# A change to a kernel

A Trainium2 kernel in raw Bass for eight cores. Each change is traced through the code before it is run; then its result is given, and at the end why.

## The inputs

From the reference program:

~~~python
kernel_name = 'mk_recurrent_d1_jaxref_4096_6a0637'
def setup_inputs(seed: int = 0):
    np.random.seed(seed)
    _w = jnp.asarray
    def _L0_attn_setup():
        import math
        import jax, jax.numpy as jnp
        import numpy as np
        B, T, E = (2, 2048, 4096)
        H, HKV = (32, 8)
        DH = E // H
        G = H // HKV
        ROPE_THETA = 500000.0
        ROPE_FACTOR = 32.0
        HI_FREQ_FACTOR = 4.0
        LO_FREQ_FACTOR = 1.0
        ORIG_CTX = 8192
        def _rope_cos_sin(t_len):
            inv_freq = 1.0 / ROPE_THETA ** (jnp.arange(0, DH, 2, dtype=jnp.float32) / DH)
            wavelen = 2.0 * math.pi / inv_freq
            cut_lo = ORIG_CTX / HI_FREQ_FACTOR
            cut_hi = ORIG_CTX / LO_FREQ_FACTOR
            inv_freq = jnp.where(wavelen > cut_hi, inv_freq / ROPE_FACTOR, inv_freq)
            smooth = (ORIG_CTX / wavelen - LO_FREQ_FACTOR) / (HI_FREQ_FACTOR - LO_FREQ_FACTOR)
            smoothed = (1.0 - smooth) * inv_freq / ROPE_FACTOR + smooth * inv_freq
            is_medium = ~(wavelen < cut_hi) & ~(wavelen > cut_lo)
            inv_freq = jnp.where(is_medium, smoothed, inv_freq)
            pos = jnp.arange(t_len, dtype=jnp.float32)
            freqs = pos[:, None] * inv_freq[None, :]
            emb = jnp.concatenate([freqs, freqs], axis=-1)
            return (jnp.cos(emb), jnp.sin(emb))
        def _rotate_half(x):
            x1, x2 = jnp.split(x, 2, axis=-1)
            return jnp.concatenate([-x2, x1], axis=-1)
        key = jax.random.key(seed)
        kx, kq, kk, kv, ko = jax.random.split(key, 5)
        w = lambda k, shape: jax.random.normal(k, shape, jnp.float32) * 0.02
        return {'x': jax.random.normal(kx, (B, T, E), jnp.float32), 'Wq': w(kq, (E, E)), 'Wk': w(kk, (HKV * DH, E)), 'Wv': w(kv, (HKV * DH, E)), 'Wo': w(ko, (E, E))}
    _L0_attn_in = _L0_attn_setup()
    def _L0_ffn_setup():
        import jax, jax.numpy as jnp
        import numpy as np
        ALPHA = 32
        R = 16
        SCALING = ALPHA / R
        key = jax.random.key(seed)
        k1, k2, k3, k4 = jax.random.split(key, 4)
        B_, S, D = (4, 2048, 4096)
        H, r, O = (8, R, 4096)
        x = jax.random.normal(k1, (B_, S, D), dtype=jnp.float32)
        A = jax.random.normal(k2, (H, r, D), dtype=jnp.float32) * 0.02
        Bm = jax.random.normal(k3, (H, O, r), dtype=jnp.float32) * 0.02
        Wr = jax.random.normal(k4, (H, D), dtype=jnp.float32) * 0.02
        br = jnp.zeros((H,), dtype=jnp.float32)
        return {'x': x, 'A': A, 'B': Bm, 'Wr': Wr, 'br': br}
    _L0_ffn_in = _L0_ffn_setup()
    _d = {
        "L0_attn_x": _L0_attn_in["x"],
        "L0_attn_Wq": _L0_attn_in["Wq"],
        "L0_attn_Wk": _L0_attn_in["Wk"],
        "L0_attn_Wv": _L0_attn_in["Wv"],
        "L0_attn_Wo": _L0_attn_in["Wo"],
        "L0_ffn_A": _L0_ffn_in["A"],
        "L0_ffn_B": _L0_ffn_in["B"],
        "L0_ffn_Wr": _L0_ffn_in["Wr"],
        "L0_ffn_br": _L0_ffn_in["br"],
    }
    _x0 = _d["L0_attn_x"]
    _d["L0_attn_x"] = jax.random.normal(jax.random.fold_in(jax.random.key(seed), 1), (8, 2048, 4096), dtype=_x0.dtype)
    del _x0
    return _d
~~~

## The kernel

This version passes the check below. Parts that the changes do not touch are left out, as marked.

~~~python
import math
import numpy as np
from contextlib import ExitStack
import concourse.bass as bass
import concourse.mybir as mybir
from concourse.bass_utils import run_bass_kernel_spmd
F32 = mybir.dt.float32
BF16 = mybir.dt.bfloat16
AF = mybir.ActivationFunctionType
ALU = mybir.AluOpType
AX = mybir.AxisListType
CSHIFT = 12.0
ISQ = 1.0 / math.sqrt(128.0)
LN_EPS = 1e-5
T, E, HKV, GQ = 2048, 4096, 8, 4
NEC = E // 128
TBL = T // 128
TCH = T // 512
NJ = T // 128
NS = HKV * GQ
LAG = 2
NXS = 8
AWN = 136
UNITS = [("v", 0, tb) for tb in range(TBL)]
UNITS += [("k", 0, tc) for tc in range(TCH)] + [("q", 0, tc) for tc in range(TCH)]
UNITS += [("v", 1, tb) for tb in range(TBL)]
U_V0, U_K0, U_Q0, U_V1 = 0, TBL, TBL + TCH, TBL + 2 * TCH
U_Q1 = 2 * TBL + 2 * TCH
N_DENSE = 1
UNITS += [("q", 1, tc) for tc in range(TCH)]
HEAD_UNITS = {0: list(range(U_Q1 + N_DENSE, U_Q1 + TCH))}
# ... lines 32 to 39 left out
NU = len(UNITS)
VST, ROPED, _r, _v = {}, {}, 0, [0, 0]
# ... lines 42 to 47 left out
SLICES = [("k", 0), ("q", 0), ("a", 0), ("q", 1)]
# ... lines 49 to 53 left out
SIDX = {s: i for i, s in enumerate(SLICES)}
UEND = {}
# ... lines 56 to 58 left out
def sl_pieces(s):
    return [(s[0], s[1], q) for q in range(5 if s[0] == "a" else 4)]
PIECES = sl_pieces(("k", 0)) + sl_pieces(("q", 0))
# ... lines 62 to 64 left out
N_A = len(PIECES)
HEAD_CASTS = {}
# ... lines 67 to 82 left out
        HEAD_CASTS[(_hg, _a)] = len(PIECES)
        PIECES.append(_x)
N_H = len(PIECES)
PIECES += [("b", 0, 2), ("b", 0, 3)]
N_B = len(PIECES)
for _eb in range(2, NEC):
    PIECES += sl_pieces(("o", _eb))
PIDX = {p: i for i, p in enumerate(PIECES)}
def p_slot(p):
    if p < N_A:
        return p % 2
    if p < N_H:
        return 0
    return p - N_H if p < N_B else PIECES[p][2]
# ... lines 97 to 103 left out
TILES = []
# ... lines 105 to 112 left out
NT = len(TILES)
PR, MK, LASTP, D_AT = [], [], {}, {}
# ... lines 115 to 124 left out
LAST_OF = {n: ck for ck, n in LASTP.items()}
H_FIRST = {}
for _n, (_hg, _kd, _tq, _f) in enumerate(TILES):
    if _kd == "A" and _tq == 0:
        H_FIRST[_hg] = _n
H_FIRST[NS] = NT
def place(n):
    hg = max(h for h in range(NS) if H_FIRST[h] <= n)
    return hg, n - H_FIRST[hg]
PLACE = [place(n) for n in range(NT)]
EXPR = {"A": (128, 1024), "B": (256, 640), "F": (0, 1024)}
def parts(kd, tq, f):
    if kd == "A":
        return [(4 * tq, 512, 512, 0), (4 * tq + 1, 128, 384, 128)]
    if kd == "B":
        return [(4 * tq + 2, 256, 256, 256), (4 * tq + 3, 512, 128, 384)]
    return [(2 * f, 0, 512, 0), (2 * f + 1, 512, 512, 0)]
FILL, U_SLOT = [], {}
# ... lines 143 to 151 left out
U_AT = {}
for _u, _n in U_SLOT.items():
    U_AT[_n] = _u
OUNITS = [(eb, tc) for eb in range(NEC) for tc in range(TCH)]
NO = len(OUNITS)
O_END = {eb: TCH * (eb + 1) for eb in range(NEC)}
NOF = 2
OFILL = [[] for _ in range(NT + LAG)]
# ... lines 160 to 163 left out
def build_nc():
    nc = bass.Bass("TRN2", target_bir_lowering=False)
    dtt = nc.dram_tensor
    x_tok = dtt("x_tok", [T, E], F32, kind="ExternalInput").ap()
# ... lines 168 to 183 left out
    with ExitStack() as ctx:
        BASE = (nc.sbuf_base + 31) // 32 * 32
        ST = BASE + 131072
        R = ST + 8192
        CN = R + 71680
        def at(name, off, cols, dt):
            return nc.alloc_sbuf_tensor_at(name, [128, cols], dt, offset=off)
        def sem(name):
            return ctx.enter_context(nc.semaphore(name))
# ... lines 193 to 197 left out
            (ST, ST + 4096, R + 59904, R + 64000, R, R + 4096, R + 8192, R + 12288))]
        xn = [at("xn%d" % i, R + 16896 + 2048 * i, 1024, BF16) for i in range(4)]
        wv = at("wv", R + 25088, 16384, BF16)
        cstage = at("cstage", R + 8192, 384, F32)
        kb = [at("kb0", R, T, BF16), at("kb1", R + 25088, T, BF16)]
        qb = [at("qb0", R + 4096, T, BF16), at("qb1", R + 29184, T, BF16)]
        wb = [at("wb0", R + 59904, NEC * AWN, BF16), at("wb1", R + 8192, NEC * AWN, BF16)]
        cosb = at("cosb", R + 16896, T, BF16)
        sinb = at("sinb", R + 20992, T, BF16)
        vb = [at("vb0", R + 33280, T, BF16), at("vb1", R + 37376, T, BF16)]
        pT = [at("pT%d" % i, R + 41472 + 2048 * i, 1024, BF16) for i in range(4)]
        sacc = [at("sacc0", R + 49664, 1024, F32), at("sacc1", ST + 4096, 1024, F32)]
        hi = at("hi", R + 53760, 512, BF16)
        lo = at("lo", R + 54784, 512, BF16)
        rd = at("rd", R + 55808, 512, F32)
        ev = [at("ev%d" % i, R + 57856 + 1024 * i, 512, BF16) for i in range(2)]
        t12 = at("t12", R + 68608, 512, BF16)
        ctst = [at("ctst%d" % i, R + 69632 + 1024 * i, 512, BF16) for i in range(2)]
        lowb = [at("lowb%d" % i, R + 69632 + 256 * i, 128, BF16) for i in range(4)]
        lowt = at("lowt", R + 25088, T, BF16)
        lows = at("lows", R + 33280, T, BF16)
        bcb = [at("bcb0", R, 2048, BF16), at("bcb1", R + 16896, 2048, BF16)]
        xr = [at("xr%d" % i, R + (4096, 6144, 20992, 23040)[i], 512, F32) for i in range(4)]
        gs = [at("gs%d" % i, R + 41472 + 2048 * i, 512, F32) for i in range(4)]
        ob = [at("ob%d" % i, R + 49664 + 2048 * i, 512, F32) for i in range(4)]
        idb = at("idb", CN, 128, BF16)
        cm2 = at("cm2", CN + 256, 256, BF16)
        ones = at("ones", CN + 768, 128, BF16)
        brr = at("brr", CN + 1024, 8, F32)
        sml = at("sml", CN + 1056, 16, F32)
# ... lines 228 to 232 left out
        C_EPS, C_SH, C_MV, C_LN, C_RS, C_NM = 0, 1, 2, 6, 8, 10
        S = [ctx.enter_context(nc.psum_tensor("S%d" % i, [128, 1024], F32)) for i in range(2)]
        P = [ctx.enter_context(nc.psum_tensor("P%d" % i, [128, 512], F32)) for i in range(2)]
        C = [ctx.enter_context(nc.psum_tensor("C%d" % i, [128, 512], F32)) for i in range(2)]
        Cb = [c.bitcast(BF16) for c in C]
        def sbank(k):
            return S[k // 2][:, (k % 2) * 512:(k % 2) * 512 + 512]
        def obank(u):
            return P[u % 6][:, :] if u % 6 < 2 else sbank(u % 6 - 2)
        c_ld, c_cast = sem("c_ld"), sem("c_cast")
        x_ld = [sem("x_ld%d" % i) for i in range(NXS)]
        st_d, mv_d = sem("st_d"), sem("mv_d")
        ln_d, rs_d, nm_d = sem("ln_d"), sem("rs_d"), sem("nm_d")
        nv, na = sem("nv"), sem("na")
        tr_mm, tr_ev = sem("tr_mm"), sem("tr_ev")
        wv_ld = [sem("wv_ld%d" % i) for i in range(8)]
        wv_c = sem("wv_c")
        w_ld = [sem("w_ld%d" % i) for i in range(4)]
        w_cast = sem("w_cast")
        pj_mm, pj_ev = sem("pj_mm"), sem("pj_ev")
        v_st = [sem("v_st0"), sem("v_st1")]
        v_ld = [sem("v_ld0"), sem("v_ld1")]
        rope_m, rope_d = sem("rope_m"), sem("rope_d")
        aw_mm = sem("aw_mm")
        rt_lg, rt_mx, rt_ex = sem("rt_lg"), sem("rt_mx"), sem("rt_ex")
        rt_rc, rt_sc, lb_d = sem("rt_rc"), sem("rt_sc"), sem("lb_d")
        lt_mm, lt_ev = sem("lt_mm"), sem("lt_ev")
        lw_st, lw_ld = sem("lw_st"), sem("lw_ld")
        sc_mm, act_d, mk_d = sem("sc_mm"), sem("act_d"), sem("mk_d")
        pv_mm = sem("pv_mm")
        sum_d, cb_d, h_d, hl_d = sem("sum_d"), sem("cb_d"), sem("h_d"), sem("hl_d")
        rd_d, cx_d = sem("rd_d"), sem("cx_d")
        ct_st = [sem("ct_st0"), sem("ct_st1")]
        b_ld = [sem("b_ld%d" % i) for i in range(TCH)]
        b2_ld = [sem("b2_ld%d" % i) for i in range(TCH)]
        g_mm, g_act = sem("g_mm"), sem("g_act")
        o_mm, o_mul, o_add = sem("o_mm"), sem("o_mul"), sem("o_add")
        xr_ld = [sem("xr_ld%d" % i) for i in range(4)]
        o_st = [sem("o_st%d" % i) for i in range(4)]
        def bigb(tb, c):
            o = (tb // 4) * NEC * 512 + c * 512 + (tb % 4) * 128
            return big[:, o:o + 128]
        def bigc(tc, c):
            o = tc * NEC * 512 + c * 512
            return big[:, o:o + 512]
        def pwidth(kind, q):
            return 256 if kind == "a" and q == 4 else 1024
        def psrc(p):
            kind, n, q = PIECES[p]
            cs = slice(q * 1024, q * 1024 + pwidth(kind, q))
            if kind == "a":
                return awr[:, cs]
            if kind == "b":
                return bcat[:, cs]
            if kind == "cos":
                return cosf[:, cs]
            if kind == "sin":
                return sinf[:, cs]
            return {"k": wk4, "q": wq4, "v": wv4, "o": wo4}[kind][n, :, cs]
        def pdst(p):
            kind, n, q = PIECES[p]
            cs = slice(q * 1024, q * 1024 + pwidth(kind, q))
            if kind == "v":
                return wv[:, cs]
            if kind == "b":
                return bcb[q // 2][:, q % 2 * 1024:q % 2 * 1024 + 1024]
            if kind == "cos":
                return cosb[:, cs]
            if kind == "sin":
                return sinb[:, cs]
            return wb[SIDX[(kind, n)] % 2][:, cs]
        blk = ctx.enter_context(nc.Block("main"))
        @blk.sync
        def _(sp):
            def load_x(xq):
                tb, qq = xq // 4, xq % 4
                if xq >= NXS:
                    otb, oqq = (xq - NXS) // 4, (xq - NXS) % 4
                    if oqq < 3:
                        sp.wait_ge(nv, 3 * otb + oqq + 1)
                    else:
                        sp.wait_ge(na, otb + 1)
                if xq == 6:
                    sp.wait_ge(c_cast, 2)
                sp.dma_start(out=xs[xq % NXS][:, :],
                             in_=x_tok[tb * 128:(tb + 1) * 128, qq * 1024:(qq + 1) * 1024]
                             ).then_inc(x_ld[xq % NXS], 16)
            def load_piece(p):
                s = p_slot(p)
                w = pwidth(PIECES[p][0], PIECES[p][2])
                if P_PREV[p] is not None:
                    sp.wait_ge(w_cast, P_PREV[p] + 1)
                sp.dma_start(out=st[s][:, 0:w], in_=psrc(p)).then_inc(w_ld[s], 16)
            sp.dma_start(out=cstage[:, 0:128], in_=identf[:, :]).then_inc(c_ld, 16)
            sp.dma_start(out=cstage[:, 128:384], in_=cmaskf[:, :]).then_inc(c_ld, 16)
            sp.dma_start(out=brr[:, :], in_=brh[:, :]).then_inc(c_ld, 16)
            for xq in range(NXS):
                load_x(xq)
            for i in range(8):
                sp.dma_start(out=wvst[:, i * 2048:(i + 1) * 2048],
                             in_=wv4[0, :, i * 2048:(i + 1) * 2048]).then_inc(wv_ld[i], 16)
            for xq in range(NXS, 4 * TBL):
                load_x(xq)
            sp.wait_ge(nv, 3 * 14 + 2)
            for p in range(N_A):
                load_piece(p)
            sp.wait_ge(pj_mm, U_V1 + TBL)
            sp.wait_ge(v_st[0], 16 * VST[U_V0 + 14])
            sp.wait_ge(v_st[1], 16 * VST[U_V0 + 15])
            sp.dma_start(out=vb[0][:, :], in_=vscr[0, :, :]).then_inc(v_ld[0], 16)
            load_piece(N_A)
            sp.wait_ge(lt_ev, TBL)
            sp.dma_start(out=lowd[:, :], in_=lowt[:, :]).then_inc(lw_st, 16)
            def load_last(tc):
                sp.wait_ge(ct_st[tc % 2], 16 * (2 * (NS - 1) + tc // 2 + 1))
                if tc == 0:
                    sp.wait_ge(pj_mm, NU)
                o = tc * NEC * 512 + (NS - 2) * 512
                sp.dma_start(out=big[:, o:o + 1024], in_=ctxs[tc, :, (NS - 2) * 512:NS * 512]
                             ).then_inc(b2_ld[tc], 16)
            for n in range(NT + 1):
                if n and TILES[n - 1][1] == "D":
                    hg, _, tq, _ = TILES[n - 1]
                    ck = 4 * hg + tq
                    sp.wait_ge(cx_d, ck + 1)
                    sp.dma_start(out=ctxs[tq, :, hg * 512:(hg + 1) * 512], in_=ctst[ck % 2][:, :]
                                 ).then_inc(ct_st[ck % 2], 16)
                    if hg == NS - 1:
                        if tq:
                            load_last(tq - 1)
                        if tq == 3:
                            load_last(3)
                if n == NT:
                    break
                ph, pi = PLACE[n]
                if (ph, pi) in HEAD_CASTS:
                    p = HEAD_CASTS[(ph, pi)] + 1
                    if p < N_H:
                        load_piece(p)
                if ph % GQ == 1 and pi == 5 and ph // GQ + 1 < HKV:
                    h = ph // GQ + 1
                    if h >= 2:
                        sp.wait_ge(pv_mm, PR[H_FIRST[GQ * (h - 1)]])
                    if h == 4:
                        sp.wait_ge(v_st[0], 16 * VST[U_V1 + 14])
                        sp.wait_ge(v_st[1], 16 * VST[U_V1 + 15])
                    sp.dma_start(out=vb[h % 2][:, :], in_=vscr[h, :, :]).then_inc(v_ld[h % 2], 16)
                if (ph, pi) == (NS - 3, 9):
# ... lines 381 to 383 left out
            def load_xr(u):
                eb, tc = OUNITS[u]
                if u >= 4:
                    sp.wait_ge(o_add, u - 3)
                sp.dma_start(out=xr[u % 4][:, :], in_=xT[eb * 128:(eb + 1) * 128, tc * 512:(tc + 1) * 512]
                             ).then_inc(xr_ld[u % 4], 16)
            def store_out(u):
                eb, tc = OUNITS[u]
                sp.wait_ge(o_add, u + 1)
                sp.dma_start(out=outT[eb * 128:(eb + 1) * 128, tc * 512:(tc + 1) * 512], in_=ob[u % 4][:, :]
                             ).then_inc(o_st[u % 4], 16)
            sp.wait_ge(rope_d, ROPED[NU - 1])
            sp.wait_ge(sc_mm, NT)
            for u in range(3):
                load_xr(u)
            load_piece(N_H)
            sp.wait_ge(hl_d, 4 * NS)
            load_piece(N_H + 1)
            for p in range(N_B, N_B + 4):
# ... lines 403 to 416 left out
        def _(pe):
            def transposes(tb, qq):
                k = 4 * tb + qq
                if qq < 3:
                    pe.wait_ge(nv, 3 * tb + qq + 1)
                else:
                    pe.wait_ge(na, tb + 1)
                if k >= 2:
                    pe.wait_ge(tr_ev, k - 1)
                for cc in range(8):
                    mm = pe.transpose(Cb[k % 2][:, cc * 128:(cc + 1) * 128],
                                      xn[qq][:, cc * 128:(cc + 1) * 128], idb[:])
                mm.then_inc(tr_mm)
            def v_part(u, qq):
                _, half, tb = UNITS[u]
                if qq == 0 and u >= 2:
                    pe.wait_ge(pj_ev, u - 1)
                for c in range(8 * qq, 8 * qq + 8):
                    if half == 0 and tb == 0 and c % 4 == 0:
                        pe.wait_ge(wv_c, c // 4 + 1)
                    if half == 1 and tb == 0 and c % 2 == 0:
                        pe.wait_ge(w_cast, PIDX[("v", 1, c // 2)] + 1)
                    mm = pe.matmul(P[u % 2][:, :], bigb(tb, c), wv[:, c * 512:(c + 1) * 512],
                                   start=(c == 0), stop=(c == NEC - 1))
                if qq == 3:
                    mm.then_inc(pj_mm)
            def qk_mm(u, c):
                kind, n, tc = UNITS[u]
                i = SIDX[(kind, n)]
                if c == 0:
                    pe.wait_ge(pj_ev, u - 1)
                if tc == 0 and c % 8 == 0:
                    pe.wait_ge(w_cast, PIDX[(kind, n, c // 8)] + 1)
                mm = pe.matmul(P[u % 2][:, :], wb[i % 2][:, c * 128:(c + 1) * 128], bigc(tc, c),
                               start=(c == 0), stop=(c == NEC - 1))
                if c == NEC - 1:
                    mm.then_inc(pj_mm)
            pe.wait_ge(c_cast, 2)
            for tb in range(TBL + 1):
                for qq in range(4):
# ... lines 457 to 459 left out
                    if tb < TBL:
                        transposes(tb, qq)
            for u in range(U_K0, U_V1):
                for c in range(NEC):
                    qk_mm(u, c)
# ... lines 465 to 467 left out
            def low_t(tb):
                pe.wait_ge(lb_d, tb + 1)
                if tb >= 2:
                    pe.wait_ge(lt_ev, tb - 1)
                pe.transpose(Cb[tb % 2][:, 0:128], lowb[tb % 4][:, :], idb[:]).then_inc(lt_mm)
            for tb in range(TBL):
                if tb >= 4:
                    pe.wait_ge(lb_d, tb - 3)
                for c in range(NEC):
                    if tb == 0:
                        pe.wait_ge(w_cast, PIDX[("a", 0, (c * AWN + AWN - 1) // 1024)] + 1)
                    mm = pe.matmul(sbank(tb % 4)[:, 0:AWN], bigb(tb, c), wb[0][:, c * AWN:(c + 1) * AWN],
                                   start=(c == 0), stop=(c == NEC - 1))
                mm.then_inc(aw_mm)
                if tb >= 3:
                    low_t(tb - 3)
            for u in range(U_Q1, U_Q1 + N_DENSE):
                for c in range(NEC):
                    qk_mm(u, c)
            for tb in range(TBL - 3, TBL):
                low_t(tb)
            def o_part(u, c):
                eb, tc = OUNITS[u]
                if c == 0:
                    if u < NOF:
                        pe.wait_ge(pj_ev, NU - 1 + u)
                    elif u < 6:
                        pe.wait_ge(act_d, NT)
                    else:
                        pe.wait_ge(o_mul, u - 5)
                if tc == 0 and c % 8 == 0:
                    pe.wait_ge(w_cast, PIDX[("o", eb, c // 8)] + 1)
                if eb == 0 and c == 0:
                    pe.wait_ge(b_ld[tc], 16)
                if eb == 0 and c == NS - 2:
                    pe.wait_ge(b2_ld[tc], 16)
                mm = pe.matmul(obank(u), wb[SIDX[("o", eb)] % 2][:, c * 128:(c + 1) * 128], bigc(tc, c),
                               start=(c == 0), stop=(c == NEC - 1))
                if c == NEC - 1:
                    mm.then_inc(o_mm)
            def scores(n):
                hg, kd, tq, f = TILES[n]
                h, ck = hg // GQ, 4 * hg + tq
                if n < 2:
                    pe.wait_ge(lb_d, TBL)
                else:
                    pe.wait_ge(act_d, n - 1)
                if kd == "D":
                    pe.wait_ge(hl_d, ck + 1)
                    pe.matmul(S[n % 2][:, 0:512], ones[:], hi[:, :], start=True, stop=False)
                    pe.matmul(S[n % 2][:, 0:512], ones[:], lo[:, :], start=False, stop=True
                              ).then_inc(sc_mm)
                else:
                    if kd == "A":
                        pe.wait_ge(rope_d, ROPED[UEND[("q", hg)] - TCH + tq])
                        pe.wait_ge(rope_d, ROPED[UEND[("k", h)] - TCH + tq])
                    for j, o, w, t0 in parts(kd, tq, f):
                        mm = pe.matmul(S[n % 2][:, o:o + w], kb[h % 2][:, j * 128:(j + 1) * 128],
                                       qb[hg % 2][:, tq * 512 + t0:tq * 512 + t0 + w],
                                       start=True, stop=True)
                    mm.then_inc(sc_mm)
            for n in range(NT + LAG):
                if n < NT - 1:
                    scores(n)
# ... lines 532 to 536 left out
                m = n - LAG
                if m >= 0 and TILES[m][1] != "D":
                    hg, kd, tq, f = TILES[m]
                    h, ck = hg // GQ, 4 * hg + tq
                    if kd == "A":
                        if ck >= 2:
                            pe.wait_ge(cx_d, ck - 1)
                        else:
                            pe.wait_ge(lt_ev, TBL)
                        if tq == 0 and hg % GQ == 0:
                            pe.wait_ge(v_ld[h % 2], 16 * (h // 2 + 1))
                    pe.wait_ge(act_d, m + 1)
                    if kd in "AB":
                        pe.wait_ge(mk_d, MK[m])
                    for j, o, w, t0 in parts(kd, tq, f):
                        mm = pe.matmul(C[ck % 2][:, t0:t0 + w], vb[h % 2][:, j * 128:(j + 1) * 128],
                                       pT[PR[m] % 4][:, o:o + w], start=(j == 4 * tq),
                                       stop=(m == LASTP[ck] and j == parts(kd, tq, f)[1][0]))
                    mm.then_inc(pv_mm)
                for u, c in fl[len(fl) // 2:]:
# ... lines 557 to 560 left out
            def gate(u):
                eb, tc = OUNITS[u]
                if u >= 2:
                    pe.wait_ge(g_act, u - 1)
                else:
                    pe.wait_ge(cx_d, 4 * NS - 1 + u)
                pe.matmul(C[u % 2][:, :], bcb[eb // 16][:, eb % 16 * 128:eb % 16 * 128 + 128],
                          lows[:, tc * 512:(tc + 1) * 512], start=True, stop=True).then_inc(g_mm)
            pe.wait_ge(lw_ld, 16)
            pe.wait_ge(w_cast, PIDX[("b", 0, 1)] + 1)
            gate(0)
            for u in range(NOF):
# ... lines 573 to 575 left out
            for u in range(NOF, NO):
                for c in range(NEC):
                    if c == NEC // 2:
                        if u == TCH * 16:
                            pe.wait_ge(w_cast, PIDX[("b", 0, 3)] + 1)
                        gate(u)
                    o_part(u, c)
        @blk.vector
        def _(v):
            def cast_piece(p):
                kind, n, q = PIECES[p]
                s = p_slot(p)
                if p == N_H:
                    v.wait_ge(w_cast, N_H)
                if q == 0 and (kind, n) in SIDX:
                    i = SIDX[(kind, n)]
                    if i <= 1:
                        v.wait_ge(na, TBL)
                    if i >= 2:
                        k2, n2 = SLICES[i - 2]
                        if k2 == "a":
                            v.wait_ge(aw_mm, TBL)
                        elif k2 == "o":
                            v.wait_ge(o_mm, O_END[n2])
                        else:
                            v.wait_ge(pj_mm, UEND[(k2, n2)])
                if kind == "cos" and q == 0:
                    v.wait_ge(tr_mm, 4 * TBL)
                if kind == "v" and q == 0:
                    v.wait_ge(pj_mm, U_V0 + TBL)
                v.wait_ge(w_ld[s], 16 * P_SEQ[p])
                w = pwidth(kind, q)
                v.tensor_copy(pdst(p), st[s][:, 0:w]).then_inc(w_cast)
            def rope(u):
                kind, n, tc = UNITS[u]
                dst = (kb if kind == "k" else qb)[n % 2]
                src = ev[u % 2]
                cs = slice(tc * 512, (tc + 1) * 512)
                v.wait_ge(pj_ev, u + 1)
                if ROPED[u] > 1:
                    v.wait_ge(rope_d, ROPED[u] - 1)
                v.tensor_tensor(t12[0:64, :], src[64:128, :], sinb[64:128, cs], ALU.mult)
                v.tensor_tensor(t12[64:128, :], src[0:64, :], sinb[0:64, cs], ALU.mult)
                v.tensor_tensor(dst[:, cs], src[:, :], cosb[:, cs], ALU.mult).then_inc(rope_m)
                v.wait_ge(rope_m, ROPED[u])
                v.tensor_tensor(dst[:, cs], dst[:, cs], t12[:, :], ALU.add).then_inc(rope_d)
            v.memset(sml[:, C_EPS:C_EPS + 1], LN_EPS)
            v.memset(sml[:, C_SH:C_SH + 1], -CSHIFT)
            v.memset(ones[:, :], 1.0)
            v.wait_ge(c_ld, 48)
            v.tensor_copy(idb[:, :], cstage[:, 0:128]).then_inc(c_cast)
            v.tensor_copy(cm2[:, :], cstage[:, 128:384]).then_inc(c_cast)
            def stats(tb, qq):
                xq = 4 * tb + qq
                b = tb % 2
                v.wait_ge(x_ld[xq % NXS], 16 * (xq // NXS + 1))
                for q in range(2):
                    k6 = (qq * 2 + q) * 6
                    bn = v.bn_stats(bst[b][:, k6:k6 + 6], xs[xq % NXS][:, q * 512:(q + 1) * 512])
                if qq == 3:
                    bn.then_inc(st_d)
                    v.wait_ge(st_d, tb + 1)
                    v.bn_aggr(sml[:, C_MV + 2 * b:C_MV + 2 * b + 2], bst[b][:, :]).then_inc(mv_d)
            for qq in range(4):
                stats(0, qq)
            for tb in range(TBL):
# ... lines 642 to 644 left out
                v.scalar_tensor_tensor(sml[:, nm:nm + 1], sml[:, mv:mv + 1], -1.0,
                                       sml[:, rs:rs + 1], ALU.mult, ALU.mult).then_inc(nm_d)
                for qq in range(3):
                    xq = 4 * tb + qq
                    if tb:
                        v.wait_ge(tr_mm, 4 * (tb - 1) + qq + 1)
                    v.tensor_scalar(xn[qq][:, :], xs[xq % NXS][:, :], sml[:, mv:mv + 1],
                                    sml[:, rs:rs + 1], ALU.subtract, ALU.mult).then_inc(nv)
                    if tb + 1 < TBL:
                        stats(tb + 1, qq)
                if tb + 1 < TBL:
                    stats(tb + 1, 3)
                if tb == 0:
                    for i in range(8):
                        v.wait_ge(wv_ld[i], 16)
                        v.tensor_copy(wv[:, i * 2048:(i + 1) * 2048],
                                      wvst[:, i * 2048:(i + 1) * 2048]).then_inc(wv_c)
            for p in range(PIDX[("v", 1, 0)]):
                cast_piece(p)
            v.wait_ge(w_cast, PIDX[("sin", 0, 1)] + 1)
            for k in range(8):
                rope(U_K0 + k)
                cast_piece(PIDX[("v", 1, 2 * k)])
                cast_piece(PIDX[("v", 1, 2 * k + 1)])
            for p in range(PIDX[("a", 0, 0)], N_A):
                cast_piece(p)
            for tb in range(TBL + 1):
                if tb < TBL:
                    b = tb % 2
                    v.wait_ge(aw_mm, tb + 1)
                    v.tensor_tensor(lg[b][:, :], sbank(tb % 4)[:, 128:136], brr[:, :], ALU.add).then_inc(rt_lg)
                    v.wait_ge(rt_lg, tb + 1)
                    v.reduce_max(rtv[:, b:b + 1], lg[b][:, :], axis=AX.X, negate=True).then_inc(rt_mx)
                if tb:
                    t = tb - 1
# ... lines 680 to 685 left out
                    v.tensor_scalar(sc8[b][:, :], ex[b][:, :], rtv[:, 4 + b:5 + b], 8.0,
                                    ALU.mult, ALU.mult).then_inc(rt_sc)
                    v.wait_ge(rt_sc, t + 1)
                    if t >= 4:
                        v.wait_ge(lt_mm, t - 3)
                    v.tensor_tensor(lowb[t % 4].rearrange("p (h r) -> p h r", r=16),
                                    sbank(t % 4)[:, 0:128].rearrange("p (h r) -> p h r", r=16),
                                    sc8[b][:, :].unsqueeze(2).broadcast_to([128, 8, 16]), ALU.mult).then_inc(lb_d)
            for u in range(U_Q1, U_Q1 + N_DENSE):
                rope(u)
            for n in range(NT + 1):
                if n and TILES[n - 1][1] == "D":
                    hg, _, tq, _ = TILES[n - 1]
                    ck = 4 * hg + tq
                    v.wait_ge(rd_d, ck + 1)
                    v.wait_ge(pv_mm, PR[LASTP[ck]] + 1)
                    if ck >= 2:
                        v.wait_ge(ct_st[ck % 2], 16 * (ck // 2))
                    v.tensor_tensor(ctst[ck % 2][:, :], C[ck % 2][:, :], rd[:, :], ALU.mult).then_inc(cx_d)
                if n < NT and TILES[n][1] != "D":
                    hg, kd, tq, f = TILES[n]
                    ck = 4 * hg + tq
                    sa = sacc[ck % 2]
                    p = pT[PR[n] % 4]
                    if kd == "A":
                        if ck >= 2:
                            v.wait_ge(hl_d, ck - 1)
                        v.memset(sa[:, 0:128], 0.0)
                        v.wait_ge(mk_d, MK[n])
                        v.tensor_copy(sa[:, 128:1024], p[:, 128:1024]).then_inc(sum_d)
                    elif kd == "B":
                        v.wait_ge(mk_d, MK[n])
                        v.wait_ge(sum_d, PR[n])
                        v.tensor_tensor(sa[:, 256:512], sa[:, 256:512], p[:, 256:512], ALU.add)
                        v.tensor_tensor(sa[:, 896:1024], sa[:, 896:1024], p[:, 512:640], ALU.add).then_inc(sum_d)
                    else:
                        v.wait_ge(act_d, n + 1)
                        v.wait_ge(sum_d, PR[n])
                        v.tensor_tensor(sa[:, :], sa[:, :], p[:, :], ALU.add).then_inc(sum_d)
                    if n in LAST_OF:
                        v.wait_ge(sum_d, PR[n] + 1)
                        v.tensor_tensor(sa[:, 0:512], sa[:, 0:512], sa[:, 512:1024], ALU.add).then_inc(cb_d)
                        v.wait_ge(cb_d, ck + 1)
                        if ck:
                            v.wait_ge(sc_mm, D_AT[ck - 1] + 1)
                            v.wait_ge(hl_d, ck)
                        v.tensor_copy(hi[:, :], sa[:, 0:512]).then_inc(h_d)
                        v.wait_ge(h_d, ck + 1)
                        v.tensor_tensor(lo[:, :], sa[:, 0:512], hi[:, :], ALU.subtract).then_inc(hl_d)
                if n >= 4 and n - 4 in U_AT:
                    rope(U_AT[n - 4])
            v.wait_ge(hl_d, 4 * NS)
            v.wait_ge(cx_d, 4 * NS)
            for u in range(NO):
                v.wait_ge(o_mm, u + 1)
                v.wait_ge(g_act, u + 1)
                if u >= 4:
                    v.wait_ge(o_st[u % 4], 16 * (u // 4))
                v.tensor_tensor(ob[u % 4][:, :], obank(u), gs[u % 4][:, :], ALU.mult).then_inc(o_mul)
                if u == 1:
                    for p in range(N_H, N_B):
# ... lines 747 to 752 left out
        def _(a):
            a.preload_act_table_set("natural_log_exp_and_others")
            def evac(u):
                if u >= 2:
                    if UNITS[u - 2][0] == "v":
                        a.wait_ge(v_st[u % 2], 16 * VST[u - 2])
                    else:
                        a.wait_ge(rope_d, ROPED[u - 2])
                a.wait_ge(pj_mm, u + 1)
                a.copy(ev[u % 2][:, :], P[u % 2][:, :]).then_inc(pj_ev)
            def store_v(u):
                _, half, tb = UNITS[u]
                a.wait_ge(pj_ev, u + 1)
                a.dma_start(out=vscr[4 * half:4 * half + 4, :, tb * 128:(tb + 1) * 128].rearrange("h p d -> p h d"),
                            in_=ev[u % 2].rearrange("p (h d) -> p h d", d=128)).then_inc(v_st[u % 2], 16)
            def norm_scale(tb):
                b = tb % 2
                a.wait_ge(mv_d, tb + 1)
                a.activation(sml[:, C_LN + b:C_LN + b + 1], sml[:, C_MV + 2 * b + 1:C_MV + 2 * b + 2], AF.Ln,
                             bias=sml[:, C_EPS:C_EPS + 1], scale=1.0).then_inc(ln_d)
                a.wait_ge(ln_d, tb + 1)
                a.activation(sml[:, C_RS + b:C_RS + b + 1], sml[:, C_LN + b:C_LN + b + 1], AF.Exp,
                             bias=0.0, scale=-0.5).then_inc(rs_d)
            def norm_quarter(tb):
                b = tb % 2
                a.wait_ge(nm_d, tb + 1)
                if tb:
                    a.wait_ge(tr_mm, 4 * tb)
                a.activation(xn[3][:, :], xs[(4 * tb + 3) % NXS][:, :], AF.Identity,
                             bias=sml[:, C_NM + b:C_NM + b + 1], scale=sml[:, C_RS + b:C_RS + b + 1]).then_inc(na)
            norm_scale(0)
            norm_quarter(0)
            for tb in range(TBL):
                for qq in range(4):
                    if qq == 2 and tb + 1 < TBL:
                        norm_scale(tb + 1)
                    k = 4 * tb + qq
# ... lines 790 to 792 left out
                    o = (tb // 4) * NEC * 512 + qq * 8 * 512
                    dst = big[:, o:o + 4096].rearrange("p (c t) -> p c t", t=512)
                    a.copy(dst[:, :, (tb % 4) * 128:(tb % 4) * 128 + 128],
                           Cb[k % 2].rearrange("p (c t) -> p c t", t=128)).then_inc(tr_ev)
                if tb + 1 < TBL:
# ... lines 798 to 802 left out
            store_v(U_V0 + TBL - 1)
            for u in range(U_K0, U_V1):
                evac(u)
            for u in range(U_V1, U_V1 + TBL):
                evac(u)
                store_v(u)
            def low_evac(tb):
                a.wait_ge(lt_mm, tb + 1)
                a.copy(lowt[:, tb * 128:(tb + 1) * 128], Cb[tb % 2][:, 0:128]).then_inc(lt_ev)
            for tb in range(TBL):
# ... lines 813 to 818 left out
                if tb >= 3:
                    low_evac(tb - 3)
            for u in range(U_Q1, U_Q1 + N_DENSE):
                evac(u)
            for tb in range(TBL - 3, TBL):
                low_evac(tb)
            for n in range(NT + 1):
                if n < NT:
                    hg, kd, tq, f = TILES[n]
                    ck = 4 * hg + tq
                    a.wait_ge(sc_mm, n + 1)
                    if kd == "D":
                        if ck:
                            a.wait_ge(cx_d, ck)
                        a.activation(rd[:, :], S[n % 2][:, 0:512], AF.Ln, bias=0.0, scale=1.0).then_inc(act_d)
                        a.wait_ge(act_d, n + 1)
                        a.activation(rd[:, :], rd[:, :], AF.Exp, bias=0.0, scale=-1.0).then_inc(rd_d)
                    else:
# ... lines 837 to 840 left out
                        a.activation(pT[PR[n] % 4][:, e0:e1], S[n % 2][:, e0:e1], AF.Exp,
                                     bias=sml[:, C_SH:C_SH + 1], scale=ISQ).then_inc(act_d)
                if n and n - 1 in U_AT:
                    u = U_AT[n - 1]
                    evac(u)
                    if UNITS[u][0:2] == ("q", NS - 1):
# ... lines 847 to 862 left out
        def _(g_):
            def cast_piece(p):
                kind, n, q = PIECES[p]
                if p == N_A:
                    g_.wait_ge(w_cast, N_A)
                if q == 0 and (kind, n) in SIDX:
                    k2, n2 = SLICES[SIDX[(kind, n)] - 2]
                    if k2 == "a":
                        g_.wait_ge(aw_mm, TBL)
                    else:
                        g_.wait_ge(pj_mm, UEND[(k2, n2)])
                g_.wait_ge(w_ld[0], 16 * P_SEQ[p])
                g_.tensor_copy(pdst(p), st[0][:, :]).then_inc(w_cast)
            for n in range(NT):
                hg, kd, tq, f = TILES[n]
                if kd in "AB":
                    p = pT[PR[n] % 4]
                    o, s = (128, 384) if kd == "A" else (256, 256)
                    g_.wait_ge(act_d, n + 1)
                    d = p[:, o:o + 2 * s].rearrange("p (k t) -> p k t", t=s)[:, :, 0:128]
                    g_.tensor_tensor(d, d, cm2.rearrange("p (k t) -> p k t", t=128), ALU.mult).then_inc(mk_d)
                if PLACE[n] in HEAD_CASTS:
                    g_.wait_ge(act_d, n + 1)
                    cast_piece(HEAD_CASTS[PLACE[n]])
            for u in range(NO):
                g_.wait_ge(o_mul, u + 1)
                g_.wait_ge(xr_ld[u % 4], 16 * (u // 4 + 1))
                g_.tensor_add(ob[u % 4][:, :], ob[u % 4][:, :], xr[u % 4][:, :]).then_inc(o_add)
    return nc
def _rope_tables(T):
    DH, theta, factor, hi_f, lo_f, orig = 128, 500000.0, 32.0, 4.0, 1.0, 8192
    i = np.arange(0, DH, 2, dtype=np.float64)
    inv = 1.0 / theta ** (i / DH)
    wav = 2.0 * math.pi / inv
    cut_lo, cut_hi = orig / hi_f, orig / lo_f
    inv = np.where(wav > cut_hi, inv / factor, inv)
    smooth = (orig / wav - lo_f) / (hi_f - lo_f)
    smoothed = (1.0 - smooth) * inv / factor + smooth * inv
    is_med = ~(wav < cut_hi) & ~(wav > cut_lo)
    inv = np.where(is_med, smoothed, inv)
    pos = np.arange(T, dtype=np.float64)
    fr = pos[:, None] * inv[None, :]
    emb = np.concatenate([fr, fr], axis=1).T
    sin = np.sin(emb)
    sin[64:128] = -sin[64:128]
    return [np.ascontiguousarray(np.cos(emb).astype(np.float32)),
            np.ascontiguousarray(sin.astype(np.float32))]
def _tiles(w, n):
    return np.ascontiguousarray(w.reshape(n, 128, NEC, 128).transpose(0, 3, 2, 1).reshape(n, 128, E))
def make_inputs(x, Wq, Wk, Wv, Wo, A, B, Wr, br):
    f = np.float32
    cos, sin = _rope_tables(T)
    aw = np.concatenate([np.asarray(A, f).reshape(128, E), np.asarray(Wr, f)], axis=0)
    shared = dict(
        wq4=_tiles(np.asarray(Wq, f), NS),
        wk4=_tiles(np.asarray(Wk, f), HKV),
        wo4=_tiles(np.asarray(Wo, f), NEC),
# ... lines 920 to 923 left out
        br=np.ascontiguousarray(np.broadcast_to(np.asarray(br, f).reshape(1, 8), (128, 8))),
        cosf=cos, sinf=sin,
        identf=np.eye(128, dtype=f),
        cmaskf=np.ascontiguousarray(np.tile(
# ... lines 928 to 936 left out
def kernel(L0_attn_x, L0_attn_Wq, L0_attn_Wk, L0_attn_Wv, L0_attn_Wo,
           L0_ffn_A, L0_ffn_B, L0_ffn_Wr, L0_ffn_br):
    x = np.asarray(L0_attn_x, np.float32)
    in_maps = make_inputs(x, L0_attn_Wq, L0_attn_Wk, L0_attn_Wv, L0_attn_Wo,
                          L0_ffn_A, L0_ffn_B, L0_ffn_Wr, L0_ffn_br)
    nc = build_nc()
    res = run_bass_kernel_spmd(nc, in_maps, core_ids=list(range(len(in_maps))))
    out = np.stack([np.asarray(r["outT"], np.float32).T for r in res.results])
    return np.ascontiguousarray(out)
~~~

## The check

Each version is built for the chip and then run in the instruction-level simulator with its race detector on. The run must end, and the outputs must be finite and agree with the reference within bounds. A version can fail by a data race, a semaphore race, a deadlock, NaN or inf, wrong values, a read of memory that it has not written, or a refusal by the build. The simulator fills memory that was never written with NaN and refuses most reads of bytes that still belong to an earlier tile.

## Change 1, to the kernel above

~~~diff
--- before.py
+++ after.py
@@ -207,11 +207,10 @@
         vb = [at("vb0", R + 33280, T, BF16), at("vb1", R + 37376, T, BF16)]
         pT = [at("pT%d" % i, R + 41472 + 2048 * i, 1024, BF16) for i in range(4)]
         sacc = [at("sacc0", R + 49664, 1024, F32), at("sacc1", ST + 4096, 1024, F32)]
-        hi = at("hi", R + 53760, 512, BF16)
-        lo = at("lo", R + 54784, 512, BF16)
+        hl = at("hl", R + 53760, 512, BF16)
         rd = at("rd", R + 55808, 512, F32)
         ev = [at("ev%d" % i, R + 57856 + 1024 * i, 512, BF16) for i in range(2)]
-        t12 = at("t12", R + 68608, 512, BF16)
+        evs = at("evs", R + 68608, 512, BF16)
         ctst = [at("ctst%d" % i, R + 69632 + 1024 * i, 512, BF16) for i in range(2)]
         lowb = [at("lowb%d" % i, R + 69632 + 256 * i, 128, BF16) for i in range(4)]
         lowt = at("lowt", R + 25088, T, BF16)
@@ -252,6 +251,7 @@
         pj_mm, pj_ev = sem("pj_mm"), sem("pj_ev")
         v_st = [sem("v_st0"), sem("v_st1")]
         v_ld = [sem("v_ld0"), sem("v_ld1")]
+        sw_ld = sem("sw_ld")
         rope_m, rope_d = sem("rope_m"), sem("rope_d")
         aw_mm = sem("aw_mm")
         rt_lg, rt_mx, rt_ex = sem("rt_lg"), sem("rt_mx"), sem("rt_ex")
@@ -261,6 +261,7 @@
         sc_mm, act_d, mk_d = sem("sc_mm"), sem("act_d"), sem("mk_d")
         pv_mm = sem("pv_mm")
         sum_d, cb_d, h_d, hl_d = sem("sum_d"), sem("cb_d"), sem("h_d"), sem("hl_d")
+        fd_p, fd_d = sem("fd_p"), sem("fd_d")
         rd_d, cx_d = sem("rd_d"), sem("cx_d")
         ct_st = [sem("ct_st0"), sem("ct_st1")]
         b_ld = [sem("b_ld%d" % i) for i in range(TCH)]
@@ -317,6 +318,12 @@
                 sp.dma_start(out=xs[xq % NXS][:, :],
                              in_=x_tok[tb * 128:(tb + 1) * 128, qq * 1024:(qq + 1) * 1024]
                              ).then_inc(x_ld[xq % NXS], 16)
+            def swap(u):
+                sp.wait_ge(pj_ev, u + 1)
+                if ROPED[u] > 1:
+                    sp.wait_ge(rope_d, ROPED[u] - 1)
+                sp.dma_start(out=evs[0:64, :], in_=ev[u % 2][64:128, :]).then_inc(sw_ld, 16)
+                sp.dma_start(out=evs[64:128, :], in_=ev[u % 2][0:64, :]).then_inc(sw_ld, 16)
             def load_piece(p):
                 s = p_slot(p)
                 w = pwidth(PIECES[p][0], PIECES[p][2])
@@ -336,11 +343,15 @@
             sp.wait_ge(nv, 3 * 14 + 2)
             for p in range(N_A):
                 load_piece(p)
+                if p >= PIDX[("v", 1, 0)] and p % 2 == 0 and p < PIDX[("a", 0, 0)]:
+                    swap(U_K0 + (p - PIDX[("v", 1, 0)]) // 2)
             sp.wait_ge(pj_mm, U_V1 + TBL)
             sp.wait_ge(v_st[0], 16 * VST[U_V0 + 14])
             sp.wait_ge(v_st[1], 16 * VST[U_V0 + 15])
             sp.dma_start(out=vb[0][:, :], in_=vscr[0, :, :]).then_inc(v_ld[0], 16)
             load_piece(N_A)
+            for u in range(U_Q1, U_Q1 + N_DENSE):
+                swap(u)
             sp.wait_ge(lt_ev, TBL)
             sp.dma_start(out=lowd[:, :], in_=lowt[:, :]).then_inc(lw_st, 16)
             def load_last(tc):
@@ -365,6 +376,8 @@
                 if n == NT:
                     break
                 ph, pi = PLACE[n]
+                if n >= 2 and n - 2 in U_AT:
+                    swap(U_AT[n - 2])
                 if (ph, pi) in HEAD_CASTS:
                     p = HEAD_CASTS[(ph, pi)] + 1
                     if p < N_H:
@@ -514,9 +527,7 @@
                     pe.wait_ge(act_d, n - 1)
                 if kd == "D":
                     pe.wait_ge(hl_d, ck + 1)
-                    pe.matmul(S[n % 2][:, 0:512], ones[:], hi[:, :], start=True, stop=False)
-                    pe.matmul(S[n % 2][:, 0:512], ones[:], lo[:, :], start=False, stop=True
-                              ).then_inc(sc_mm)
+                    pe.matmul(S[n % 2][:, 0:512], ones[:], hl[:, :], start=True, stop=True).then_inc(sc_mm)
                 else:
                     if kd == "A":
                         pe.wait_ge(rope_d, ROPED[UEND[("q", hg)] - TCH + tq])
@@ -609,16 +620,13 @@
             def rope(u):
                 kind, n, tc = UNITS[u]
                 dst = (kb if kind == "k" else qb)[n % 2]
-                src = ev[u % 2]
                 cs = slice(tc * 512, (tc + 1) * 512)
                 v.wait_ge(pj_ev, u + 1)
-                if ROPED[u] > 1:
-                    v.wait_ge(rope_d, ROPED[u] - 1)
-                v.tensor_tensor(t12[0:64, :], src[64:128, :], sinb[64:128, cs], ALU.mult)
-                v.tensor_tensor(t12[64:128, :], src[0:64, :], sinb[0:64, cs], ALU.mult)
-                v.tensor_tensor(dst[:, cs], src[:, :], cosb[:, cs], ALU.mult).then_inc(rope_m)
+                v.tensor_tensor(dst[:, cs], ev[u % 2][:, :], cosb[:, cs], ALU.mult)
+                v.wait_ge(sw_ld, 32 * ROPED[u])
+                v.tensor_tensor(evs[:, :], evs[:, :], sinb[:, cs], ALU.mult).then_inc(rope_m)
                 v.wait_ge(rope_m, ROPED[u])
-                v.tensor_tensor(dst[:, cs], dst[:, cs], t12[:, :], ALU.add).then_inc(rope_d)
+                v.tensor_tensor(dst[:, cs], dst[:, cs], evs[:, :], ALU.add).then_inc(rope_d)
             v.memset(sml[:, C_EPS:C_EPS + 1], LN_EPS)
             v.memset(sml[:, C_SH:C_SH + 1], -CSHIFT)
             v.memset(ones[:, :], 1.0)
@@ -724,14 +732,20 @@
                         v.tensor_tensor(sa[:, :], sa[:, :], p[:, :], ALU.add).then_inc(sum_d)
                     if n in LAST_OF:
                         v.wait_ge(sum_d, PR[n] + 1)
-                        v.tensor_tensor(sa[:, 0:512], sa[:, 0:512], sa[:, 512:1024], ALU.add).then_inc(cb_d)
-                        v.wait_ge(cb_d, ck + 1)
-                        if ck:
-                            v.wait_ge(sc_mm, D_AT[ck - 1] + 1)
-                            v.wait_ge(hl_d, ck)
-                        v.tensor_copy(hi[:, :], sa[:, 0:512]).then_inc(h_d)
-                        v.wait_ge(h_d, ck + 1)
-                        v.tensor_tensor(lo[:, :], sa[:, 0:512], hi[:, :], ALU.subtract).then_inc(hl_d)
+                        v.tensor_tensor(sa[0:64, 0:512], sa[0:64, 0:512], sa[0:64, 512:1024], ALU.add
+                                        ).then_inc(cb_d)
+                if n and n - 1 in LAST_OF:
+                    ck = LAST_OF[n - 1]
+                    sa = sacc[ck % 2]
+                    v.wait_ge(fd_p, ck + 1)
+                    v.tensor_tensor(sa[0:64, 0:512], sa[0:64, 0:512], sa[0:64, 512:1024], ALU.add).then_inc(fd_d)
+                    v.wait_ge(fd_d, ck + 1)
+                    if ck:
+                        v.wait_ge(sc_mm, D_AT[ck - 1] + 1)
+                        v.wait_ge(hl_d, ck)
+                    v.tensor_copy(hl[0:64, :], sa[0:64, 0:512]).then_inc(h_d)
+                    v.wait_ge(h_d, ck + 1)
+                    v.tensor_tensor(hl[64:128, :], sa[0:64, 0:512], hl[0:64, :], ALU.subtract).then_inc(hl_d)
                 if n >= 4 and n - 4 in U_AT:
                     rope(U_AT[n - 4])
             v.wait_ge(hl_d, 4 * NS)
@@ -873,6 +887,7 @@
                         g_.wait_ge(pj_mm, UEND[(k2, n2)])
                 g_.wait_ge(w_ld[0], 16 * P_SEQ[p])
                 g_.tensor_copy(pdst(p), st[0][:, :]).then_inc(w_cast)
+            ncast = 0
             for n in range(NT):
                 hg, kd, tq, f = TILES[n]
                 if kd in "AB":
@@ -881,9 +896,19 @@
                     g_.wait_ge(act_d, n + 1)
                     d = p[:, o:o + 2 * s].rearrange("p (k t) -> p k t", t=s)[:, :, 0:128]
                     g_.tensor_tensor(d, d, cm2.rearrange("p (k t) -> p k t", t=128), ALU.mult).then_inc(mk_d)
+                if n in LAST_OF:
+                    ck = LAST_OF[n]
+                    sa = sacc[ck % 2]
+                    g_.wait_ge(cb_d, ck + 1)
+                    g_.wait_ge(mk_d, MK[n])
+                    g_.wait_ge(w_cast, ncast)
+                    g_.tensor_tensor(sa[0:64, 512:1024], sa[64:128, 0:512], sa[64:128, 512:1024], ALU.add
+                                     ).then_inc(fd_p)
+                    g_.wait_ge(fd_p, ck + 1)
                 if PLACE[n] in HEAD_CASTS:
                     g_.wait_ge(act_d, n + 1)
                     cast_piece(HEAD_CASTS[PLACE[n]])
+                    ncast = HEAD_CASTS[PLACE[n]] + 1
             for u in range(NO):
                 g_.wait_ge(o_mul, u + 1)
                 g_.wait_ge(xr_ld[u % 4], 16 * (u // 4 + 1))
@@ -904,7 +929,7 @@
     fr = pos[:, None] * inv[None, :]
     emb = np.concatenate([fr, fr], axis=1).T
     sin = np.sin(emb)
-    sin[64:128] = -sin[64:128]
+    sin[0:64] = -sin[0:64]
     return [np.ascontiguousarray(np.cos(emb).astype(np.float32)),
             np.ascontiguousarray(sin.astype(np.float32))]
 def _tiles(w, n):
~~~

### Trace

1. The hunks in order.
- SBUF: `hi`/`lo` become `hl` at R+53760, 1024 bytes. `t12` becomes `evs` at R+68608, same size.
- Semaphores added: `sw_ld`, `fd_p`, `fd_d`.
- SP: new `swap(u)`, called in three places (piece loop, after `load_piece(N_A)`, and in the tile loop at `n - 2 in U_AT`).
- PE: the D tile is one matmul over `hl`.
- Vector: `rope` uses `evs`; the row-sum fold is split, and its second half moves one tile later.
- Pool: a cross-partition add into `sa[0:64, 512:1024]`, with waits and `ncast`.
- Host: the sine sign flips on rows 0:64 instead of 64:128.

2. Rope arithmetic. Before, `t12[0:64] = src[64:128]*sinb[64:128]` with those rows negated gave -x2·sin. Now `evs[0:64]` holds `ev[64:128]` and multiplies `sinb[0:64]`, now negated: -x2·sin again. The upper half gives x1·sin with positive rows. The two sine halves have equal magnitude because `emb` is `fr` twice. The values agree.

3. Is `evs` safe as a DMA destination? `wb0` is 32·136·2 = 8704 bytes from R+59904 and ends at R+68608. `evs` ends at R+69632, where `ctst0` starts. The last x buffer, at R+64000, ends at R+68096. Nothing printed overlaps. Both halves are written before the multiply: `v.wait_ge(sw_ld, 32 * ROPED[u])`.

4. Can `sw_ld` be met early? The two DMAs of one swap share it, and the Trainium skill warns that an intermediate count does not say which DMA landed. Here the wait is for the full total. For ROPED=1 it is 32. The next swap waits `rope_d >= 1`, which follows that wait, so no increment of swap 2 can fill it. The same holds at ROPED=9 (288) and at the last unit. The `rope_d` wait also orders the overwrite of `evs` after the add that reads it.

5. Reuse of `ev`. The swap reads after `pj_ev >= u+1`. `evac(u+2)` waits `rope_d, ROPED[u]`, and that rope waited for the complete `sw_ld`. So neither the DMA nor the cosine multiply can still be reading. The cosine multiply carries no increment, but a later multiply on the same FIFO engine increments `rope_m`, which the add waits for. The Trainium skill calls this engine strict FIFO; the add reads `dst` after two instructions and a completion wait.

6. Startup order for deadlock. Vector does rope(K0+k), then casts v pieces 2k and 2k+1. With k, q, cos and sin taking 4+4+2+2 pieces, the first v piece is index 12 (the order line is left out, but its parity does not alter the quotient used). SP loads 12, swaps K0, loads 13, loads 14 (needs cast 12, which is after rope K0), then swaps K0+1. Rope K0+1 needs casts 12 and 13, both loaded. Last trip: load 26, swap K0+7, load 27. Vector follows the same order. The projection evacuation behind `pj_ev` needs k/q weights cast earlier, the v units before them and older ropes, so no cycle forms. The dense q1 unit: SP waits `pj_ev` for U_Q1, which depends on PE, ACT and Vector work that needs no later SP command.

7. Tile loop for deadlock. A unit at slot m is evacuated by ACT in step m+1, swapped by SP in step m+2, and roped by Vector in step m+4. A D store in SP step m+2 needs Vector step m+2, whose earlier ropes belong to slots up to m-3, swapped by SP step m-1. Could the swap's `rope_d` wait block? The previous unit at m' ropes in step m'+4. A head has 8+12+4 = 24 tiles and at most eight q/k units, so about three tiles separate units (slot lines are left out), and m'+4 is at most about m+1. What Vector needs there, such as `ct_st` for two chunks earlier, has been issued by SP. Head-cast loads are issued one cast ahead. The last slot must be at most NT-4 for Vector's own loop, so SP reaches its step before the break.

8. Fold values. Vector adds the two column halves on rows 0:64. Pool writes `sa[64:128,0:512] + sa[64:128,512:1024]` into `sa[0:64,512:1024]`. Vector adds that to `sa[0:64,0:512]`, so each row p holds the total of partitions p and p+64. `hl[0:64]` is its bf16 rounding and `hl[64:128]` the remainder. One matmul with `ones` over 128 rows sums rounding plus remainder in every output row, the same denominator as two accumulating matmuls. All 128 rows of `hl` are written before `hl_d`.

9. Fold ordering. Pool waits `cb_d >= ck+1`: Vector has finished reading `sa[0:64,512:1024]`, and its preceding `sum_d` wait covers rows 64:128. Vector waits `fd_p`, then `fd_d` before the copy, then `h_d` before the subtract. Overwriting `hl` waits `sc_mm >= D_AT[ck-1]+1`, so PE's reading is complete. The next use of this `sacc` is chunk ck+2, whose A tile waits `hl_d >= ck+1`, after the whole fold. The next chunk's A at L+1 needs only `hl_d >= ck`, completed already. No race is left.

10. Does moving the fold to step L+1 block? If the D tile is at L+1, PE waits `hl_d` while Vector's step L+1 has no tile body and goes straight to the fold. If another tile is at L+1, PE issues its scores before D, and ACT and Pool serve it; Pool passed step L because `cb_d` was incremented in Vector step L. The last D is at NT-1, so L is at most NT-2 and its fold lies inside the loop.

11. Operand legality. Pool's operands are all SBUF fp32, with both inputs starting at partition 64 and the output at 0. The Trainium skill describes cores owning 16 partitions but also a Pool instruction reading partitions that a different core wrote, requiring a semaphore wait. The preceding `mk_d`, `w_cast` (own cast count, harmless 0 at first) and following `fd_p` waits supply that. It states no ban on an output start different from the inputs' start; a residual risk remains. Vector's subtract has both inputs at partition 0 and output at 64, and the swaps are plain same-dtype SBUF DMAs from SP.

12. End phase. `ob` covers R+49664 to R+57856, including `hl` and `sacc0`. Vector waits `hl_d, 4 * NS` and `cx_d` first, and both imply Pool's adds are done. SP's load over `sacc1` also follows `hl_d`. Three semaphores do not approach 256.

13. Weighing: no fault was found. The riskiest access is Pool's write to `sa[0:64, 512:1024]`, closed by `g_.wait_ge(cb_d, ck + 1)` before and `v.wait_ge(fd_p, ck + 1)` after. What stays open is the shifted Pool operand's legality and the left-out slot tables. The forecast is a pass.

Verdict before the run: it passes the check (chance of passing: 82 in 100).

### Result

The version passed the check. It also gave the right result on a Trainium2 chip.

## Why change 1 passed

A near version failed with a data race:

~~~text
RaceCondition: Serialization hazard (Pool instruction with Q7 core 0 reading SBUF partitions 64-79 then Pool instruction with Q7 core 4 reading SBUF partitions 64-79): the earlier instruction is Pool instruction #7 and engine Pool is only synchronized with Pool instructions through #6 when the current instruction issues; two Q7 cores both reading, or both writing, the same 16 SBUF partitions at the same time can corrupt data and hang the Pool engine (seen on trn2 hardware). Make the Pool engine wait for the earlier instruction's completion before it issues the current one.
Earlier instruction:
[cut]
~~~

From that version to this one:

~~~diff
--- before.py
+++ after.py
@@ -888,4 +888,5 @@
                 g_.wait_ge(w_ld[0], 16 * P_SEQ[p])
                 g_.tensor_copy(pdst(p), st[0][:, :]).then_inc(w_cast)
+            ncast = 0
             for n in range(NT):
                 hg, kd, tq, f = TILES[n]
@@ -900,9 +901,13 @@
                     sa = sacc[ck % 2]
                     g_.wait_ge(cb_d, ck + 1)
+                    g_.wait_ge(mk_d, MK[n])
+                    g_.wait_ge(w_cast, ncast)
                     g_.tensor_tensor(sa[0:64, 512:1024], sa[64:128, 0:512], sa[64:128, 512:1024], ALU.add
                                      ).then_inc(fd_p)
+                    g_.wait_ge(fd_p, ck + 1)
                 if PLACE[n] in HEAD_CASTS:
                     g_.wait_ge(act_d, n + 1)
                     cast_piece(HEAD_CASTS[PLACE[n]])
+                    ncast = HEAD_CASTS[PLACE[n]] + 1
             for u in range(NO):
                 g_.wait_ge(o_mul, u + 1)
~~~

The easiest place to break is Pool's new fold, which reads `sa[64:128, 0:512]` and `sa[64:128, 512:1024]`. Its Q7 cores are counted from start partition 64, so core 0 reads partitions 64-79. Pool's mask multiplies and piece casts start at partition 0, where core 4 owns 64-79.

The message states the rule: two Q7 cores must not both read, or both write, the same 16 partitions at the same time. The Trainium skill's GPSIMD page adds that consecutive Pool instructions are no barrier between cores.

The near version kept `g_.wait_ge(cb_d, ck + 1)` but had no Pool wait on `fd_p` after the fold. Its message names core 0 reading 64-79, then core 4 reading 64-79, with Pool synchronized only through #6 when #7 was the earlier instruction. Only the fold reads from start partition 64, so instruction #7 is a fold, and the later one is a Pool instruction that starts at partition 0, a mask multiply or cast.

`g_.wait_ge(fd_p, ck + 1)`, placed directly after the fold, closes that order. `g_.wait_ge(w_cast, ncast)` closes the reverse order for a cast still running when the fold begins. For a mask, `g_.wait_ge(cb_d, ck + 1)` already implies completion, because Vector waits on `mk_d` before the sums that precede `cb_d`; `g_.wait_ge(mk_d, MK[n])` states that order directly. `ncast` carries the count of the last Pool cast. No run shows the effect of leaving out only one of these waits (not run).

The trace in hindsight. The forecast was right. Step 11 decided it, by naming the waits around the fold on Pool's own queue. It argued from data that a different core wrote, while the run's hazard is two cores reading the same partitions.

Step 13 is right that `g_.wait_ge(cb_d, ck + 1)` and `v.wait_ge(fd_p, ck + 1)` order Pool's write against Vector, but wrong to call that write the riskiest access. The near version has both lines and raced on the fold's reads of partitions 64-79; `g_.wait_ge(fd_p, ck + 1)` closes the order that the message reports.

Step 7's spacing of "about three tiles" between units rested on left-out slot lines. The result settles the open doubt about the shifted operand's legality, in the check and on the chip, and shows that the unseen slots did not deadlock.

To carry over. When a change adds a Pool instruction whose operands start at another partition than its Pool neighbours', map the Q7 cores from each operand's start. Then look for completion waits on Pool's own queue both before and after it, reads against reads included.
